# A change to a kernel

A Trainium2 kernel in raw Bass. Each change is traced through the code before it is run; then its result is given, and at the end why.

## The inputs

From the reference program:

~~~python
kernel_name = 'mk_vit_tower_cls_d4_tok_img768_r4_22caa5'
~~~

The reference program's inputs, by name, type and shape:

~~~text
x: float32 [64, 3, 84, 84]
cls_tok: float32 [1, 1, 192]
L0_tok_conv_w: float32 [192, 3, 16, 16]
L0_tok_conv_b: float32 [192]
L0_tok_pos_table: float32 [1024, 192]
L0_attn_qA: float32 [192, 48]
L0_attn_qB: float32 [48, 192]
L0_attn_kA: float32 [192, 48]
L0_attn_kB: float32 [48, 192]
L0_attn_vA: float32 [192, 48]
L0_attn_vB: float32 [48, 192]
L0_attn_o_w: float32 [192, 192]
L0_ffn_gate_w: float32 [192, 32]
L0_ffn_gate_b: float32 [32]
L0_ffn_w1: float32 [32, 192, 768]
L0_ffn_b1: float32 [32, 768]
L0_ffn_w2: float32 [32, 768, 192]
L0_ffn_b2: float32 [32, 192]
L1_attn_qkv_w: float32 [2304, 192]
L1_attn_proj_w: float32 [192, 768]
L1_attn_proj_b: float32 [192]
L1_attn_tab_kv: float32 [30, 64]
L1_attn_tab_kh: float32 [30, 64]
L1_attn_tab_vv: float32 [30, 64]
L1_attn_tab_vh: float32 [30, 64]
L1_ffn_Wg: float32 [192, 8]
L1_ffn_W1: float32 [8, 192, 768]
L1_ffn_b1: float32 [8, 768]
L1_ffn_W2: float32 [8, 768, 192]
L1_ffn_b2: float32 [8, 192]
L2_attn_qkv_w: float32 [576, 192]
L2_attn_proj_w: float32 [192, 192]
L2_attn_proj_b: float32 [192]
L2_attn_rand_matrix: float32 [12, 16, 32]
L2_ffn_ln1_g: float32 [192]
L2_ffn_ln1_b: float32 [192]
L2_ffn_in_w: float32 [576, 192]
L2_ffn_in_b: float32 [576]
L2_ffn_out_w: float32 [192, 192]
L2_ffn_out_b: float32 [192]
L2_ffn_mlp_w1: float32 [192, 768]
L2_ffn_mlp_b1: float32 [768]
L2_ffn_mlp_w2: float32 [768, 192]
L2_ffn_mlp_b2: float32 [192]
L2_ffn_ln2_g: float32 [192]
L2_ffn_ln2_b: float32 [192]
L2_ffn_gate_w: float32 [4, 192]
L2_ffn_gate_b: float32 [4]
L2_ffn_exp_w1: float32 [4, 192, 768]
L2_ffn_exp_b1: float32 [4, 768]
L2_ffn_exp_w2: float32 [4, 768, 192]
L2_ffn_exp_b2: float32 [4, 192]
L3_attn_Wq: float32 [192, 192]
L3_attn_bq: float32 [192]
L3_attn_Wk: float32 [192, 192]
L3_attn_bk: float32 [192]
L3_attn_Wv: float32 [192, 192]
L3_attn_bv: float32 [192]
L3_attn_Wo: float32 [192, 192]
L3_attn_bo: float32 [192]
L3_ffn_g1: float32 [192]
L3_ffn_b1: float32 [192]
L3_ffn_g2: float32 [192]
L3_ffn_b2: float32 [192]
L3_ffn_Wr: float32 [192]
L3_ffn_br: float32 []
L3_ffn_Wq: float32 [192, 192]
L3_ffn_bq: float32 [192]
L3_ffn_Wk: float32 [192, 192]
L3_ffn_bk: float32 [192]
L3_ffn_Wv: float32 [192, 192]
L3_ffn_bv: float32 [192]
L3_ffn_Wo: float32 [192, 192]
L3_ffn_bo: float32 [192]
L3_ffn_Wm: float32 [192, 192]
L3_ffn_bm: float32 [192]
L3_ffn_W1: float32 [192, 768]
L3_ffn_bf1: float32 [768]
L3_ffn_W2: float32 [768, 192]
L3_ffn_bf2: float32 [192]
~~~

## The kernel

This version passes the check below. Parts that the changes do not touch are left out, as marked.

~~~python
import numpy as np
import concourse.bass as bass
from concourse import mybir
from contextlib import ExitStack
F32 = mybir.dt.float32
F32R = mybir.dt.float32r
I32 = mybir.dt.int32
ALU = mybir.AluOpType
ACT = mybir.ActivationFunctionType
AX = mybir.AxisListType
D = 192
DA = 128
DB = D - DA
IMG, SLOT = 64, 26
SIDE = 5
TOK = IMG * SLOT
TILES = TOK // 128
HID = 768
HC = HID // 128
PIX = 768
BLOCKS = [(0, 3), (3, 3), (6, 3), (9, 4)]
RAW = 2 * HID + HC * D
# ... lines 23 to 28 left out
        self.sem, self.at = sem, at
class Attention:
    def __init__(self, dram, kind, H, d, G, qk, qcol, vcol, C, dve_steps, scale=1.0, bias=None, vb=None, ob=None,
# ... lines 32 to 34 left out
        self.scale, self.bias, self.vb, self.ob, self.no = scale, bias, vb, ob, no
        self.no_q = 4 if kind == "performer" else NC
        self.R, self.NC, self.HCH, self.low_rank, self.mix = R, NC, H // NC, low_rank, mix
class Columns:
# ... lines 39 to 43 left out
    def __getitem__(self, name):
        a, w = self.at[name]
        return slice(a, a + w)
    def lo(self, name):
        return self.at[name][0]
SHAPE_COLS = Columns([("ident", 128), ("head16", 6), ("head32", 3), ("head64", 2), ("cos", SLOT), ("sin", SLOT),
                      ("causal", SLOT), ("halfnorm", D), ("relv", 50), ("relh", 50), ("order8", 8)])
DATA_COLS = Columns([("L0_b1", 32 * HC), ("L1_b1", 8 * HC), ("L2m_b1", HC), ("L2e_b1", 4 * HC), ("L3_b1", HC),
                     ("L2f_qb", 2), ("L2f_kb", 2), ("L3a_qb", 2), ("L3a_kb", 2), ("L3f_qb", 2), ("L3f_kb", 2),
                     ("L1_ob", 2), ("L2a_ob", 2), ("L2f_ob", 2), ("L3a_ob", 2), ("L3f_ob", 2),
                     ("ln_L2f1", 4), ("ln_L2f2", 4), ("ln_L3f1", 4), ("ln_L3f2", 4),
# ... lines 55 to 57 left out
ROW_COLS = Columns([("ones", 128), ("L0_gb", 32), ("L1_gb", 8), ("L2_gb", 4),
                    ("L3_br", 2), ("L2f_vb", D), ("L3a_vb", D), ("L3f_vb", D), ("L2m_b2", D), ("L3_b2", D),
                    ("L3_bo", D), ("L3_bm", D)])
def vit_tower(nc, a, out, stop=99):
    ctx = ExitStack()
    def sb(name, shape, dt=F32, scope=None):
        return (scope or ctx).enter_context(nc.sbuf_tensor(name, shape, dt))
# ... lines 65 to 70 left out
    with ctx:
        h_tok = sb("h_tok", [128, TILES, D])
        y_tok = sb("y_tok", [128, TILES, D])
        n_tok = sb("n_tok", [128, TILES, D])
        feat = sb("feat", [128, 2, TOK])
        XP = TOK + 8
        xa_hi = sb("xa_hi", [128, XP], F32R)
        xa_lo = sb("xa_lo", [128, XP], F32R)
        xb = sb("xb", [128, XP], F32R)
        shp = sb("shp", [128, SHAPE_COLS.n])
        dat = sb("dat", [128, DATA_COLS.n])
        row = sb("row", [1, ROW_COLS.n])
        gate = sb("gate", [128, TILES, 32])
        gate_t = feat[0:32, 1, :]
        gsc = feat[:, 0, :].rearrange("p (k n) -> p k n", k=4)
        stats = sb("stats", [128, TILES, 6])
        mv = sb("mv", [128, TILES, 2])
        rstd = sb("rstd", [128, 4, TILES])
        sml = sb("sml", [128, 160])
        gw_hi = sb("gw_hi", [128, 2, 32], F32R)
        gw_lo = sb("gw_lo", [128, 2, 32], F32R)
        ex = ExitStack()
        raw = [sb(f"raw{j}", [128, RAW], scope=ex) for j in range(2)]
        w1_hi = [sb(f"w1_hi{j}", [128, 2, HID], F32R, ex) for j in range(2)]
        w1_lo = [sb(f"w1_lo{j}", [128, 2, HID], F32R, ex) for j in range(2)]
        w2 = [sb(f"w2_{j}", [128, HC, 2 * D], F32R, ex) for j in range(2)]
# ... lines 97 to 102 stand in the diff
        conv_w = sb("conv_w", [128, PIX // 128, D], scope=cv)
        tok0 = sb("tok0", [128, TILES, D], scope=cv)
        conv_row = sb("conv_row", [1, TOK + D], scope=cv)
        cv.close()
        AW, NARROW = 5760, 2304
        nr = ExitStack()
        sb("wp_narrow", [128, NARROW], F32R, nr)
        spare = sb("spare", [128, AW - NARROW], scope=nr)
        nr.close()
        at = ExitStack()
        wp_hi = sb("wp_hi", [128, AW], F32R, at)
        wp_lo = sb("wp_lo", [128, AW], F32R, at)
        xs = sb("xs", [128, 3, 512], F32R, at)
        o_hi = sb("o_hi", [128, 6 * 208], F32R, at)
        o_lo = sb("o_lo", [128, 6 * 208], F32R, at)
# ... lines 118 to 136 left out
        bank = [pb(f"bank{j}") for j in range(8)]
        pix_in = [ctx.enter_context(nc.semaphore(f"pix_in{c}")) for c in range(PIX // 128)]
        names = ["consts_in", "conv_in", "phase_done", "dve_step", "act_step", "pool_step",
                 "w_in0", "w_in1", "w_split", "h_full", "h_act", "h_split", "y_full", "y_used", "att_in",
# ... lines 141 to 160 left out
        def beside(phase, *others):
# ... lines 162 to 166 left out
            all_of = (phase,) + others
# ... lines 168 to 174 left out
        def conv_phase():
            b = base(job_full=TILES, job_used=TILES)
            def tensor(pe):
                pe.wait_ge(s["conv_in"].sem, 32)
                PC = PIX // 128
                def product(t, c):
                    nc.tensor.matmul(bank[t % 8][:, 0:D], pix[:, c, 128 * t:128 * t + 128], conv_w[:, c, :],
                                     start=c == 0, stop=False)
                def bias(t):
                    nc.tensor.matmul(bank[t % 8][:, 0:D], conv_row[0:1, 128 * t:128 * t + 128],
# ... lines 185 to 190 left out
                for t in range(8):
                    bias(t)
                for t in range(8, TILES):
# ... lines 194 to 196 left out
                    bias(t)
            def vector(dve):
                dve.wait_ge(s["consts_in"].sem, 16 * CONSTS)
                for t in range(TILES):
                    dve.wait_ge(s["job_full"].sem, b["job_full"] + t + 1)
                    nc.vector.tensor_tensor(h_tok[:, t, :], bank[t % 8][:, 0:D], tok0[:, t, :],
                                            ALU.add).then_inc(s["job_used"].sem, 1)
            phases.append(dict(tensor=tensor, vector=vector))
        def norm_phase(src, dst, *others):
            b = base(dve_step=2 * TILES + 2, act_step=1, scale_full=1)
            ON_DVE = 7
            def vector(dve):
                for t in range(TILES):
                    nc.vector.bn_stats(stats[:, t, :], src[:, t, :]).then_inc(s["dve_step"].sem, 1)
# ... lines 211 to 220 left out
                                               ALU.mult).then_inc(s["scale_full"].sem, 1)
                for t in range(ON_DVE):
                    nc.vector.tensor_scalar(dst[:, t, :], src[:, t, :], mv[:, t, 0:1], rstd[:, 2, t:t + 1],
                                            ALU.subtract, ALU.mult)
            def scalar(act):
                preload(ACT.Sqrt)
                act.wait_ge(s["dve_step"].sem, b["dve_step"] + 2 * TILES + 1)
                nc.scalar.activation(rstd[:, 1, :], rstd[:, 0, :], ACT.Sqrt).then_inc(s["act_step"].sem, 1)
                act.wait_ge(s["scale_full"].sem, b["scale_full"] + 1)
                for t in range(ON_DVE, TILES):
                    nc.scalar.activation(dst[:, t, :], src[:, t, :], ACT.Identity, bias=rstd[:, 3, t:t + 1],
                                         scale=rstd[:, 2, t:t + 1])
            phases.append(beside(dict(vector=vector, scalar=scalar), *others))
        def transpose_b(o, x):
            ident = shp[:, SHAPE_COLS["ident"]]
# ... lines 236 to 242 stand in the diff
                return bank[2 * i][:, 0:128 * n], bank[2 * i + 1][:, 0:128 * n]
            def tensor(pe):
                for i, (t0, n) in enumerate(TBLK):
                    if norm_of is not None:
                        pe.wait_ge(s["normed"].sem, b["normed"] + i + 1)
                    pa, pbk = banks(i, n)
                    for j in range(n):
                        y = src[:, t0 + j, :]
                        nc.tensor.transpose(pa[:, 128 * j:128 * j + 128], y[:, 0:DA], ident)
                        ins = transpose_b(pbk[:, 128 * j:128 * j + 128], y)
                    ins.then_inc(s["t_full"].sem, 1)
            def scalar(act):
                def root(i):
                    t0, n = TBLK[i]
# ... lines 257 to 259 left out
                def normalise(i):
                    t0, n = TBLK[i]
                    act.wait_ge(s["scale_full"].sem, b["scale_full"] + i + 1)
                    for t in range(t0, t0 + n):
                        ins = nc.scalar.activation(src[:, t, :], norm_of[:, t, :], ACT.Identity,
                                                   bias=rstd[:, 3, t:t + 1], scale=rstd[:, 2, t:t + 1])
                    ins.then_inc(s["normed"].sem, 1)
                def high(i):
                    t0, n = TBLK[i]
                    act.wait_ge(s["t_full"].sem, b["t_full"] + i + 1)
                    for part in range(2):
                        src_p = banks(i, n)[part]
                        c = slice(128 * t0, 128 * (t0 + n))
                        for o in ((feat[:, part, c],) if ln else ((xa_hi, xb)[part][:, c],)):
                            if ln:
                                g = DATA_COLS.lo(ln) + part
                                ins = nc.scalar.activation(o, src_p, ACT.Identity, bias=dat[:, g + 2:g + 3],
# ... lines 277 to 282 stand in the diff
                    root(0)
                    root(1)
                    normalise(0)
                    root(2)
                    normalise(1)
                    root(3)
                    high(0)
                    normalise(2)
                    normalise(3)
                else:
                    high(0)
                for i in range(1, 4):
                    high(i)
            def vector(dve):
                def statistics(i):
                    t0, n = TBLK[i]
                    first = b["dve_step"] + 2 * t0 + i
                    for t in range(t0, t0 + n):
                        nc.vector.bn_stats(stats[:, t, :], norm_of[:, t, :]).then_inc(s["dve_step"].sem, 1)
# ... lines 302 to 316 left out
                if norm_of is not None:
# ... lines 318 to 325 left out
                for i, (t0, n) in enumerate(TBLK):
                    dve.wait_ge(s["hi_full"].sem, b["hi_full"] + i + 1)
                    c = slice(128 * t0, 128 * (t0 + n))
                    pa, pbk = banks(i, n)
                    va, vb = (feat[:, 0, c], feat[64:128, 1, c]) if ln else (pa, pbk[64:128, :])
                    if ln:
                        nc.vector.tensor_copy(xa_hi[:, c], feat[:, 0, c]).then_inc(s["hi_step"].sem, 1)
                        nc.vector.tensor_copy(xb[:, c], feat[:, 1, c]).then_inc(s["hi_step"].sem, 1)
                        dve.wait_ge(s["hi_step"].sem, b["hi_step"] + 2 * i + 2)
                    nc.vector.tensor_tensor(xa_lo[:, c], va, xa_hi[:, c].bitcast(F32), ALU.subtract)
                    nc.vector.tensor_tensor(xb[64:128, c], vb, xb[64:128, c].bitcast(F32), ALU.subtract)\
                        .then_inc(s["lo_full"].sem, 1)
            if norm_of is None:
                for name in ("dve_step", "root", "normed", "scale_full", "t_used"):
                    signals[name].at = b[name]
            phases.append(beside(dict(tensor=tensor, scalar=scalar, vector=vector), *others))
        def five(o, wh, wl, xh, xl, xbt, w_first, start=True, stop=True):
            parts = [(wh[0], xh), (wh[0], xl), (wl[0], xh), (wh[1], xbt), (wl[1], xbt)]
            for n, (w, x) in enumerate(parts):
                l, r = (w, x) if w_first else (x, w)
                ins = nc.tensor.matmul(o, l, r, start=start and n == 0, stop=stop and n == 4)
            return ins
        def gates(E, g_col, gb_col, kind):
# ... lines 349 to 354 left out
            def logits(pe):
                pe.wait_ge(s["dve_step"].sem, b["dve_step"] + 2)
                NJ = TOK // 4
                for j in range(4):
                    c = slice(NJ * j, NJ * (j + 1))
                    five(bank[j][0:E, 0:NJ], [gw_hi[:, 0, 0:E], gw_hi[:, 1, 0:E]],
                         [gw_lo[:, 0, 0:E], gw_lo[:, 1, 0:E]], xa_hi[:, c], xa_lo[:, c], xb[:, c], True)\
                        .then_inc(s["job_full"].sem, 1)
                pe.wait_ge(s["job_used"].sem, b["job_used"] + 4)
                for t in range(TILES):
                    o = bank[0][:, E * t:E * t + E]
                    ins = nc.tensor.matmul(o, gate_t[0:E, 128 * t:128 * t + 128],
                                           shp[0:E, SHAPE_COLS.lo("ident"):SHAPE_COLS.lo("ident") + E],
# ... lines 368 to 372 left out
            def turn(pe):
                pe.wait_ge(s["job_full"].sem, b["job_full"] + 6)
                for t in range(TILES):
                    if t >= 3:
                        pe.wait_ge(s["t_used"].sem, b["t_used"] + t - 2)
                    nc.tensor.transpose(bank[1 + t % 3][0:E, 0:128], gate[:, t, 0:E],
                                        shp[:, SHAPE_COLS["ident"]]).then_inc(s["t_full"].sem, 1)
                pe.wait_ge(s["t_used"].sem, b["t_used"] + TILES)
            def exponents(act):
                NJ = TOK // 4
                for j in range(4):
                    act.wait_ge(s["job_full"].sem, b["job_full"] + j + 1)
                    nc.scalar.activation(gate_t[0:E, NJ * j:NJ * (j + 1)], bank[j][0:E, 0:NJ], ACT.Identity)\
# ... lines 386 to 391 left out
            def keep_turned(act):
                for t in range(TILES):
                    act.wait_ge(s["t_full"].sem, b["t_full"] + t + 1)
                    nc.scalar.activation(gate_t[0:E, 128 * t:128 * t + 128], bank[1 + t % 3][0:E, 0:128],
                                         ACT.Identity).then_inc(s["t_used"].sem, 1)
            def vector(dve):
                n = [b["dve_step"]]
                link = chain(dve, s["dve_step"], n)
                w = dat[:, DATA_COLS[g_col]].rearrange("p (k e) -> p k e", k=2)
# ... lines 401 to 403 left out
                lg = bank[0][:, 0:TILES * E].rearrange("p (t e) -> p t e", e=E)
# ... lines 405 to 458 left out
        def split_weights(pool, b, e, j, i, before_low=None):
# ... lines 460 to 463 left out
            r2 = raw[j][:, 2 * HID:RAW].rearrange("p (c n) -> p c n", c=HC)
            nc.gpsimd.tensor_copy(w1_hi[j][:, :, :], r1).then_inc(s["w_split"].sem, 1)
# ... lines 466 to 469 left out
            nc.gpsimd.tensor_tensor(w1_lo[j][:, :, :], r1, w1_hi[j][:, :, :].bitcast(F32),
# ... lines 471 to 474 left out
        def experts_phase(E, dram, b1_col, b2_col, res, func, weights, gating=None):
            b = base(h_full=24 * E, h_act=24 * E, h_split=24 * E, y_full=TILES * (E + 1),
# ... lines 477 to 508 left out
            def tensor(pe):
                if gating:
                    gating["tensor"][0](pe)
                def second_biases():
                    if gating:
                        gating["tensor"][1](pe)
                    for t in range(TILES):
                        if t >= 4:
                            pe.wait_ge(s["y_used"].sem, b["y_used"] + t - 3)
                        if E == 1:
                            l, r = row[0:1, ROW_COLS["ones"]], row[0:1, ROW_COLS[b2_col]]
                        else:
                            l, r = gate_t[0:E, 128 * t:128 * t + 128], dat[0:E, DATA_COLS[b2_col]]
                        nc.tensor.matmul(bank[t % 4][:, 0:D], l, r, start=True, stop=True)\
                            .then_inc(s["y_full"].sem, 1)
# ... lines 524 to 537 stand in the diff
                        n = TILES * (e + 1) + t0 + t
                        if t == 0:
                            pe.wait_ge(s["h_split"].sem, b["h_split"] + 24 * e + 6 * k + 6)
                        pe.wait_ge(s["y_used"].sem, b["y_used"] + n - (3 if t0 + t else 0))
                        o = bank[(t0 + t) % 4]
                        c = slice(128 * t, 128 * t + 128)
                        for m in range(HC):
                            nc.tensor.matmul(o[:, 0:2 * D], hid_hi[k % 2][:, m, c], w2[j][:, m, :],
                                             start=m == 0, stop=False)
                            ins = nc.tensor.matmul(o[:, 0:D], hid_lo[k % 2][:, m, c], w2[j][:, m, 0:D],
                                                   start=False, stop=m == HC - 1)
                        ins.then_inc(s["y_full"].sem, 1)
                def body(e, j, i):
                    pe.wait_ge(s["w_split"].sem, b["w_split"] + 4 * (e + 1))
                    up(e, j, 0)
# ... lines 553 to 559 left out
            def scalar(act):
# ... lines 561 to 563 left out
                def body(e, j, i):
                    for k, (t0, nt) in enumerate(BLOCKS):
                        for m in range(HC):
                            n = 24 * e + 6 * k + m
                            act.wait_ge(s["h_full"].sem, b["h_full"] + n + 1)
                            act.wait_ge(s["h_split"].sem, b["h_split"] + n - 2)
                            col = DATA_COLS.lo(b1_col) + m
                            hold(act)
                            bias = dat[:, col:col + 1] if E == 1 else dat[:, bass.ds(HC * e + col, 1)]
                            nc.scalar.activation(hid[(6 * k + m) % 3][:, 0:128 * nt],
                                                 bank[4 + (6 * k + m) % 4][:, 0:128 * nt], func,
                                                 bias=bias).then_inc(s["h_act"].sem, 1)
# ... lines 576 to 578 left out
            def vector(dve):
                if gating:
                    gating["vector"](dve)
                def add_second_biases():
                    for t in range(TILES):
                        dve.wait_ge(s["y_full"].sem, b["y_full"] + t + 1)
                        nc.vector.tensor_tensor(res[:, t, :], bank[t % 4][:, 0:D], res[:, t, :],
                                                ALU.add).then_inc(s["y_used"].sem, 1)
                def split(e, j, k):
                    t0, nt = BLOCKS[k]
                    w = 128 * nt
# ... lines 590 to 593 left out
                    for m in range(HC):
                        n = 24 * e + 6 * k + m
                        dve.wait_ge(s["h_act"].sem, b["h_act"] + n + 1)
# ... lines 597 to 603 left out
                def gather(e, j, k):
                    t0, nt = BLOCKS[k]
                    for t in range(t0, t0 + nt):
                        n = TILES * (e + 1) + t
                        dve.wait_ge(s["y_full"].sem, b["y_full"] + n + 1)
                        o = bank[t % 4]
# ... lines 610 to 616 left out
                def body(e, j, i):
                    split(e, j, 0)
                    if is_first(e):
                        add_second_biases()
                    for k in range(1, 4):
                        split(e, j, k)
# ... lines 623 to 626 left out
        def add_back_phase(res, *others):
            b = base(t_full=TILES, t_used=TILES)
            ident = shp[:, SHAPE_COLS["ident"]]
            def tensor(pe):
                for t in range(TILES):
                    if t >= 8:
                        pe.wait_ge(s["t_used"].sem, b["t_used"] + t - 7)
                    c = slice(128 * t, 128 * t + 128)
                    nc.tensor.transpose(bank[t % 8][:, 0:128], feat[:, 0, c], ident)
                    nc.tensor.transpose(bank[t % 8][:, 64:192], feat[:, 1, c], ident)\
                        .then_inc(s["t_full"].sem, 1)
            def vector(dve):
                for t in range(TILES):
                    dve.wait_ge(s["t_full"].sem, b["t_full"] + t + 1)
                    nc.vector.tensor_tensor(res[:, t, :], bank[t % 8][:, 0:D], res[:, t, :],
                                            ALU.add).then_inc(s["t_used"].sem, 1)
            phases.append(beside(dict(tensor=tensor, vector=vector), *others))
        def quantise_phase(x):
            b = base(dve_step=10, t_full=1, job_full=1)
            v = x[:, :, :].rearrange("p t d -> p (t d)")
            q = y_tok[:, :, :].rearrange("p t d -> p (t d)")
            top, one, sc, inv = (sml[:, 150 + j:151 + j] for j in range(4))
            def tensor(pe):
                pe.wait_ge(s["dve_step"].sem, b["dve_step"] + 1)
                nc.tensor.transpose(bank[0][0:1, 0:128], top, shp[:, SHAPE_COLS["ident"]])\
                    .then_inc(s["t_full"].sem, 1)
                pe.wait_ge(s["dve_step"].sem, b["dve_step"] + 4)
                nc.tensor.matmul(bank[1][:, 0:1], row[0:1, ROW_COLS["ones"]], one[0:1, :], start=True, stop=True)\
                    .then_inc(s["job_full"].sem, 1)
            def vector(dve):
# ... lines 657 to 659 left out
                link(nc.vector.tensor_reduce(one[0:1, :], bank[0][0:1, 0:128], AX.X, ALU.max))
# ... lines 661 to 663 left out
                link(nc.vector.tensor_copy(sc, bank[1][:, 0:1]))
# ... lines 665 to 672 left out
        def route_phase():
# ... lines 674 to 678 left out
            NJ = TOK // 4
# ... lines 680 to 698 left out
            def tensor(pe):
                pe.wait_ge(s["dve_step"].sem, b["dve_step"] + 2)
                for j in range(4):
                    c = slice(NJ * j, NJ * (j + 1))
                    five(bank[j][0:2, 0:NJ], [gw_hi[:, 0, 0:2], gw_hi[:, 1, 0:2]],
                         [gw_lo[:, 0, 0:2], gw_lo[:, 1, 0:2]], xa_hi[:, c], xa_lo[:, c], xb[:, c], True)\
                        .then_inc(s["job_full"].sem, 1)
                pe.wait_ge(s["bridge"].sem, b["bridge"] + 112)
                for x in range(12):
                    r, j = BROADCAST[x]
                    pe.wait_ge(s["job_used"].sem, b["job_used"] + (4 if x < 4 else x + 1))
                    src = (w_row, s_row, m_row)[r]
                    nc.tensor.matmul(bank[4 + x % 4][:, 0:NJ], row[0:1, ROW_COLS["ones"]],
                                     src[:, NJ * j:NJ * (j + 1)], start=True, stop=True).then_inc(s["job_full"].sem, 1)
            def scalar(act):
                for j in range(4):
                    act.wait_ge(s["job_full"].sem, b["job_full"] + j + 1)
                    nc.scalar.activation(s_row[:, NJ * j:NJ * (j + 1)], bank[j][0:1, 0:NJ], ACT.Sigmoid,
                                         bias=row[0:1, ROW_COLS.lo("L3_br"):ROW_COLS.lo("L3_br") + 1])\
                        .then_inc(s["job_used"].sem, 1)
            def vector(dve):
                link = chain(dve, s["dve_step"], [b["dve_step"]])
                w = dat[:, DATA_COLS["L3_r"]].rearrange("p (k e) -> p k e", k=2)
# ... lines 722 to 740 left out
                for x in range(12):
                    r, j = BROADCAST[x]
                    dve.wait_ge(s["job_full"].sem, b["job_full"] + 4 + x + 1)
                    p = bank[4 + x % 4][:, 0:NJ]
                    c = slice(NJ * j, NJ * (j + 1))
                    mc = slice(NJ // SLOT * j, NJ // SLOT * (j + 1))
                    if r == 0:
                        nc.vector.tensor_tensor(o_f[:, 0:NJ], feat[:, 0, c], p, ALU.mult)
                        link(nc.vector.tensor_tensor(o_f[:, NJ:2 * NJ], feat[:, 1, c], p, ALU.mult))
                        nc.vector.tensor_reduce(pool[:, :, mc], o_f[:, 0:2 * NJ].rearrange(
# ... lines 751 to 753 left out
                    elif r == 1:
                        for k in range(2):
                            t = nc.vector.tensor_tensor(
                                o_f[:, NJ * k:NJ * (k + 1)].rearrange("p (m t) -> p m t", t=SLOT),
                                p.rearrange("p (m t) -> p m t", t=SLOT),
                                pool[:, k, mc].unsqueeze(2).to_broadcast(g3), ALU.mult)
                        t.then_inc(s["job_used"].sem, 1)
                        dve.wait_ge(s["job_used"].sem, b["job_used"] + 4 + x + 1)
                        link(nc.vector.tensor_tensor(feat[:, :, c], feat[:, :, c], o_f[:, 0:2 * NJ].rearrange(
                            "p (c n) -> p c n", c=2), ALU.add))
                    else:
# ... lines 765 to 768 left out
                        link(nc.vector.tensor_tensor(feat[:, :, c], feat[:, :, c],
# ... lines 770 to 775 left out
        mask_b = n_tok[:, :, :].rearrange("p t d -> p (t d)")[:, 0:TOK]
        ROUTE = [0]
        def add_phase(dst, src):
            def vector(dve):
                nc.vector.tensor_tensor(dst[:, :, :], dst[:, :, :], src[:, :, :], ALU.add)
            phases.append(dict(vector=vector))
        def attention_weights(cfg, after):
# ... lines 783 to 797 left out
            def tensor(pe):
# ... lines 799 to 802 left out
                for m in range(5):
                    f = (0, 0, 1, 1, 2)[m]
                    for k in range(2):
# ... lines 806 to 808 left out
                        nc.tensor.matmul(bank[n % 4][:, 0:D], low[:, 256 * f + 128 * k:256 * f + 128 * k + 128],
                                         low[:, 768 + D * m:768 + D * m + D], start=True, stop=True)\
                            .then_inc(s["job_full"].sem, 1)
            def scalar(act):
                for m in range(5 if low_rank else 0):
                    for k in range(2):
# ... lines 815 to 817 left out
                        nc.scalar.activation(wp_raw[:, c:c + D], bank[n % 4][:, 0:D], ACT.Identity)\
# ... lines 819 to 822 left out
                nc.scalar.activation(wp_hi[:, 0:cols], wp_raw[:, 0:cols], ACT.Identity)\
# ... lines 824 to 833 left out
        def attention_phase(cfg):
# ... lines 835 to 859 left out
            dve_order += [("+shift", 0), ("+shift", 1), "split"]
# ... lines 861 to 909 left out
            def qcols(c):
                return slice(c * QW, c * QW + n)
            def wo(w, k, c0):
                return w[:, 2 * cfg.C + k * D + c0:2 * cfg.C + k * D + c0 + 128]
            def bank_of(x):
                return bank[6 + x % 2]
# ... lines 916 to 924 left out
            def gpsimd(pool):
                def stage(i):
                    for p, y in enumerate((xa_hi, xa_lo, xb)):
# ... lines 928 to 931 left out
                if rel_kind:
                    nc.gpsimd.memset(rel_table, 0.0).then_inc(s["rel_table"].sem, 1)
                    pool.wait_ge(s["rel_table"].sem, b["rel_table"] + 1)
                    for k in range(4):
                        nc.gpsimd.tensor_copy(rel_table[32 * k:32 * k + 20, 64 * k:64 * k + 64],
                                              dat[32 * k:32 * k + 20, DATA_COLS["tabv"]])\
# ... lines 938 to 949 left out
            def tensor(pe):
# ... lines 951 to 954 left out
                def scores(body, i, g):
# ... lines 956 to 961 left out
                    o = bank[4 + g % 2]
# ... lines 963 to 971 left out
                def rel_scores(body, g):
                    o = job(body, ("rel", g))
                    for im in range(4):
                        m = SLOT * (4 * g + im)
                        for c in range(NC):
                            ins = nc.tensor.matmul(o[32 * im:32 * im + 32, 40 * c:40 * c + 40],
                                                   q_t[0:R, c * QW + m:c * QW + m + 32],
                                                   dat[0:R, DATA_COLS["tabk"]], start=True, stop=True)
                    ins.then_inc(s["job_full"].sem, 1)
                def values(body, g):
# ... lines 982 to 994 left out
                    for v in range(halves):
                        pe.wait_ge(s["av_used"].sem, b["av_used"] + halves * t + v - 3)
                        hold(pe)
                        ob = bank[halves * g + v]
# ... lines 999 to 1027 left out
                def projections(body, ys):
                    m = bass.ds(n * (body.i + 1), n)
                    for y in ys:
# ... lines 1031 to 1033 left out
                        five(o[0:R, 0:n], w_pair(wp_hi, c0, R), w_pair(wp_lo, c0, R), xa_hi[:, m], xa_lo[:, m],
                             xb[:, m], True).then_inc(s["job_full"].sem, 1)
                def features(body, f):
                    first = 0 if f == "fq" else 2
                    pe.wait_ge(s["qk_ready"].sem, b["qk_ready"] + 2 * (body.i + 1) + (1 if f == "fk" else 2))
                    for c in range(4):
                        o = job(body, (f, c))[0:96, 0:n]
                        r0 = DATA_COLS.lo("rand") + D * (c // 2) + 96 * (c % 2)
                        h0 = SHAPE_COLS.lo("halfnorm") + 96 * (c % 2)
                        nc.tensor.matmul(o, dat[0:96, r0:r0 + 96], k_t[0:96, first + c // 2, 0:n],
# ... lines 1044 to 1047 left out
                def value_projections(body):
                    pe.wait_ge(s["staged"].sem, b["staged"] + 3 * (body.i + 2))
                    hold(pe)
                    for g in range(G):
                        for v in range(halves):
                            o = job(body, ("v", (g, v)))[:, 0:WH]
                            c0 = cfg.vcol + WH * v
                            gc = slice(128 * g, 128 * g + 128)
                            ins = five(o, w_pair(wp_hi, c0, WH), w_pair(wp_lo, c0, WH), xs[:, 0, gc],
# ... lines 1057 to 1061 left out
                def project_out(body):
                    pe.wait_ge(s["o_split"].sem, b["o_split"] + body.i + 1)
                    for k in range(2):
                        o = job(body, ("out", k))[:, 0:n]
                        c0 = 64 * k
                        if no == 2:
                            ins = five(o, [wo(wp_hi, 0, c0), wo(wp_hi, 1, c0)], [wo(wp_lo, 0, c0), wo(wp_lo, 1, c0)],
                                       o_hi[:, 0:n], o_lo[:, 0:n], o_hi[:, n:2 * n], True, stop=not cfg.mix)
                            if cfg.mix:
                                five(o, [wo(wp_hi, 2, c0), wo(wp_hi, 3, c0)], [wo(wp_lo, 2, c0), wo(wp_lo, 3, c0)],
                                     mixed[:, 0, :], mixed[:, 1, :], mixed[:, 2, :], True, start=False, stop=False)
                                for y, name in enumerate(("L3_bo", "L3_bm")):
                                    r0 = ROW_COLS.lo(name) + c0
                                    ins = nc.tensor.matmul(o, row[0:1, r0:r0 + 128], mask_b[0:1, bass.ds(n * body.i, n)],
                                                           start=False, stop=y == 1)
                        else:
                            for f in range(no):
                                fc = slice(n * f, n * f + n)
# ... lines 1080 to 1106 left out
            def scalar(act):
# ... lines 1108 to 1111 left out
                def projections(body, ys):
                    if cfg.kind != "performer":
                        act.wait_ge(s["k_done"].sem, b["k_done"] + body.i + 1)
                    for y in ys:
                        kind, c = qk[y]
                        p = job(body, ("qk", y))[0:R, 0:n]
                        if cfg.kind == "performer":
                            ins = nc.scalar.activation(k_t[0:R, y, 0:n], p, ACT.Identity,
                                                       scale=float(cfg.d) ** -0.25)
# ... lines 1121 to 1124 left out
                        if cfg.bias:
                            col = DATA_COLS.lo(cfg.bias + {"q": "_qb", "k": "_kb"}[kind]) + c
                            ins = nc.scalar.activation(dst, p, ACT.Identity, bias=dat[0:R, col:col + 1])
                        else:
                            ins = nc.scalar.activation(dst, p, ACT.Identity)
# ... lines 1130 to 1143 left out
                def value_projections(body):
                    for g in range(G):
                        for v in range(halves):
                            nc.scalar.activation(v_t[:, g * W + WH * v:g * W + WH * v + WH],
                                                 job(body, ("v", (g, v)))[:, 0:WH], ACT.Identity)\
                                .then_inc(s["job_used"].sem, 1)
                def rel_scores(body, g):
                    nc.scalar.activation(rel[g][:, :, :].rearrange("p h r -> p (h r)"),
                                         job(body, ("rel", g))[:, 0:240], ACT.Identity)\
                        .then_inc(s["job_used"].sem, 1)
                def exponents(i, g):
# ... lines 1155 to 1157 left out
                    nc.scalar.activation(p_t[g % 2][:, 0:H, 0:SLOT], z_t[g % 2][:, 0:H, :],
                                         ACT.Exp, scale=cfg.scale).then_inc(s["p_full"].sem, 1)
                def values(body, g):
                    t = G * body.i + g
                    if rel_kind:
                        nc.scalar.activation(rel_mass[g], job(body, ("mass", g))[:, 0:384], ACT.Identity)\
                            .then_inc(s["job_used"].sem, 1)
                    for v in range(halves):
                        act.wait_ge(s["av_full"].sem, b["av_full"] + halves * t + v + 1)
                        nc.scalar.activation(o_t[g % 2][:, v * WH:v * WH + WH], bank[halves * g + v][:, 0:WH],
                                             ACT.Identity).then_inc(s["av_used"].sem, 1)
                def turn(body, g):
                    if g == 0:
                        act.wait_ge(s["o_split"].sem, b["o_split"] + body.i)
                    for v in range(halves):
                        o = job(body, ("t", (g, v)))
                        m = no // halves
                        src = o[:, 0:128 * m].rearrange("p (c b s) -> p c b s", c=m, b=4)[:, :, :, 0:SLOT]
                        dst = o_f[:, 0:no * n].rearrange("p (c g b s) -> p c g b s", c=no, g=G, b=4)[
                            :, v * m:v * m + m, g, :, :]
                        nc.scalar.activation(dst, src, ACT.Identity).then_inc(s["job_used"].sem, 1)
                def project_out(body):
                    for k in range(2):
                        o = job(body, ("out", k))[:, 0:n]
                        hold(act)
                        dst = feat[:, k, bass.ds(n * body.i, n)]
                        if cfg.ob:
                            col = DATA_COLS.lo(cfg.ob) + k
                            ins = nc.scalar.activation(dst, o, ACT.Identity, bias=dat[:, col:col + 1])
                        else:
                            ins = nc.scalar.activation(dst, o, ACT.Identity)
# ... lines 1189 to 1212 left out
            def vector(dve):
# ... lines 1214 to 1239 left out
                def shift(body, i, g):
                    t = G * i + g
                    j = g % 2
                    sc = bank[4 + j][:, 0:H * SLOT].rearrange("p (h s) -> p h s", s=SLOT)
# ... lines 1244 to 1274 left out
                    src = sc
                    if cfg.kind == "causal":
# ... lines 1277 to 1279 left out
                        src = z
                    if cfg.kind == "rel":
# ... lines 1282 to 1293 left out
                        m0 = m12[:, 2, :].unsqueeze(2)
                        link(nc.vector.tensor_tensor(m0, rl[:, :, 0:1], rl[:, :, 10:11], ALU.add))
                        nc.vector.tensor_tensor(z[:, :, 0:1], sc[:, :, 0:1], m0, ALU.add)
# ... lines 1297 to 1301 left out
                        src = z
                    link(nc.vector.tensor_reduce(mx, src, AX.X, ALU.max))
                    nc.vector.tensor_tensor(z, src, bc(mx.unsqueeze(2), n3), ALU.subtract)\
# ... lines 1305 to 1344 left out
                def split_result(body):
                    i = body.i
                    dve.wait_ge(s["job_used"].sem, b["job_used"] + body.nth(("t", (G - 1, halves - 1))) + 1)
                    if cfg.mix:
# ... lines 1349 to 1352 left out
                        nc.vector.tensor_copy(mixed[:, 0, :], feat[:, 0, bass.ds(n * i, n)])
                        link(nc.vector.tensor_copy(mixed[:, 2, :], feat[:, 1, bass.ds(n * i, n)]))
                        nc.vector.tensor_tensor(mixed[:, 1, :], feat[:, 0, bass.ds(n * i, n)],
                                                mixed[:, 0, :].bitcast(F32), ALU.subtract)
                        nc.vector.tensor_tensor(mixed[64:128, 2, :], feat[64:128, 1, bass.ds(n * i, n)],
# ... lines 1358 to 1396 left out
        qk4 = [("q", 0), ("q", 1), ("k", 0), ("k", 1)]
        std = dict(H=12, d=16, G=4, qk=qk4, qcol=lambda x: 96 * x, vcol=2 * D, C=3 * D)
        l0 = Attention("L0_att", "causal", 6, 32, 4, [(k, c) for k in ("q", "qr", "k", "kr") for c in range(2)],
                    lambda x: 96 * x, 4 * D, 5 * D, 25, scale=32 ** -0.5, low_rank=True)
        l1 = Attention("L1_att", "rel", 12, 64, 2, [(k, c) for k in ("q", "k") for c in range(6)],
                    lambda x: 128 * x, 12 * 128, 18 * 128, 35, scale=0.125, ob="L1_ob", no=6, R=128, NC=6)
        l2a = Attention("L2_att", "performer", dve_steps=17, ob="L2a_ob", NC=4, **std)
        l2f = Attention("L2_fat", "softmax", dve_steps=17, scale=0.25, bias="L2f", vb="L2f_vb", ob="L2f_ob", **std)
        l3a = Attention("L3_att", "log2", dve_steps=41, bias="L3a", vb="L3a_vb", ob="L3a_ob", **std)
        l3f = Attention("L3_fat", "softmax", dve_steps=19, scale=0.25, bias="L3f", vb="L3f_vb", ob="L3f_ob", mix=True,
                     **std)
        def attention(cfg, res, *others):
            attention_phase(cfg)
            add_back_phase(res, *others)
        conv_phase()
# ... lines 1412 to 1424 stand in the diff
        attention(l2a, h_tok)
        norm_phase(h_tok, y_tok, attention_weights(l2f, len(phases)))
# ... lines 1427 to 1436 stand in the diff
        norm_phase(h_tok, n_tok, attention_weights(l3a, len(phases)))
        quantise_phase(n_tok)
        features_phase(n_tok)
        attention(l3a, h_tok)
        norm_phase(h_tok, y_tok)
        features_phase(n_tok, ln="ln_L3f1", norm_of=y_tok)
        ROUTE[0] = len(phases)
        route_phase()
# ... lines 1445 to 1451 stand in the diff
        loads = [(shp[:, :], a["shape_pack"]), (dat[:, :], a["data_pack"]), (row[:, :], a["row_pack"]),
                 (tok0[:, :, :], a["tok0"])]
        CONSTS = len(loads)
        started = [n for n in names if signals[n] and n not in
                   ("consts_in", "conv_in", "w_in0", "w_in1", "att_in", "out_done", "bridge", "phase_done", "holds")]
        def run(eng, kind):
            for n, ph in enumerate(phases):
                if kind in ph:
                    ph[kind](eng)
                if kind != "gpsimd":
                    eng.drain().then_inc(s["phase_done"].sem, 1)
                eng.wait_ge(s["phase_done"].sem, 3 * (n + 1))
        @block.sync
        def _(sp):
            for dst, src in ((conv_w[:, :, :], a["conv_w"]), (conv_row[:, :], a["conv_row"])):
                sp.dma_start(dst, src).then_inc(s["conv_in"].sem, 16)
            for c in range(PIX // 128):
                sp.dma_start(pix[:, c, :], a["pixels"][:, c, :]).then_inc(pix_in[c], 16)
            for dst, src in loads:
                sp.dma_start(dst, src).then_inc(s["consts_in"].sem, 16)
# ... lines 1472 to 1475 left out
            sp.dma_start(out, h_tok[:, :, :]).then_inc(s["out_done"].sem, 16)
# ... lines 1477 to 1497 left out
def shape_pack():
    o = np.zeros((128, SHAPE_COLS.n), np.float32)
    p = np.arange(128)
    o[p, SHAPE_COLS.lo("ident") + p] = 1
    for name, d, rows in (("head16", 16, 96), ("head32", 32, 96), ("head64", 64, 128)):
        r = np.arange(rows)
        o[r, SHAPE_COLS.lo(name) + r // d] = 1
# ... lines 1505 to 1529 left out
def expert_pack(w1, w2):
    E = w1.shape[0]
# ... lines 1532 to 1537 left out
    o[:, :, 2 * HID:] = w2.reshape(E, HC, 128, D).transpose(0, 2, 1, 3).reshape(E, 128, HC * D)
    return o
def chunked_bias(b):
    return b.reshape(-1, HC, 128).transpose(2, 0, 1).reshape(128, -1)
def layout(i):
    g = {k: np.asarray(v) for k, v in i.items()}
    f = np.float32
    dat = np.zeros((128, DATA_COLS.n), f)
    row = np.zeros((1, ROW_COLS.n), f)
    def col(name, v):
        dat[:v.shape[0], DATA_COLS[name]] = v
# ... lines 1549 to 1560 left out
    for name, gg, bb in (("ln_L2f1", g["L2_ffn_ln1_g"], g["L2_ffn_ln1_b"]), ("ln_L2f2", g["L2_ffn_ln2_g"], g["L2_ffn_ln2_b"]),
                         ("ln_L3f1", g["L3_ffn_g1"], g["L3_ffn_b1"]), ("ln_L3f2", g["L3_ffn_g2"], g["L3_ffn_b2"])):
# ... lines 1563 to 1594 left out
    row[0, ROW_COLS.lo("L3_br")] = g["L3_ffn_br"]
# ... lines 1596 to 1605 left out
    arrays = {
        "conv_row": np.concatenate([(np.arange(TOK) % SLOT != 0).astype(f), g["L0_tok_conv_b"]])[None],
        "shape_pack": shape_pack(), "data_pack": dat, "row_pack": row,
# ... lines 1609 to 1652 left out
~~~

## The check

Each version is built for the chip and then run in the instruction-level simulator with its race detector on. The run must end, and the outputs must be finite and agree with the reference within bounds. A version can fail by a data race, a semaphore race, a deadlock, NaN or inf, wrong values, a read of memory that it has not written, or a refusal by the build. The simulator fills memory that was never written with NaN and refuses most reads of bytes that still belong to an earlier tile. The race detector takes semaphore waits and drains, with what follows from them, as order. Queue order serves between TensorE's matmuls and transposes, except in the row-tile case below; on another engine it does not order a compute instruction's write after an earlier compute instruction's read, whatever the distance. It also counts as data races, when nothing orders them, two engines on one PSUM bank and 32-partition quadrant, reads included; two matmuls from different row tiles of one tiling mode into one bank and quadrant; and two Pool instructions in which different Q7 cores both read or both write the same 16 partitions, the cores being counted from each operand's start partition. A wait on an engine's compute instruction covers its earlier compute instructions. Most reads of SBUF or PSUM bytes last written under another tensor's name are refused, padding included.

## Change 1, to the kernel above

~~~diff
--- before.py
+++ after.py
@@ -97,6 +97,7 @@
         hid = [sb(f"hid{j}", [128, 512], scope=ex) for j in range(3)]
         hid_hi = [sb(f"hid_hi{j}", [128, HC, 512], F32R, ex) for j in range(2)]
         hid_lo = [sb(f"hid_lo{j}", [128, HC, 512], F32R, ex) for j in range(2)]
+        xc = sb("xc", [128, XP], F32R, ex)
         ex.close()
         cv = ExitStack()
         pix = sb("pix", [128, PIX // 128, TOK], scope=cv)
@@ -236,7 +237,7 @@
             nc.tensor.transpose(o, x[:, DB:D], ident)
             return nc.tensor.transpose(o[0:DB, :], x[:, DA:D], ident)
         TBLK = [(0, 2), (2, 4), (6, 4), (10, 3)]
-        def features_phase(src, *others, ln=None, norm_of=None):
+        def features_phase(src, *others, ln=None, norm_of=None, twin=False):
             b = base(t_full=4, t_used=4, dve_step=2 * TILES + 4, root=4, normed=4, hi_full=4, scale_full=4, lo_full=4, hi_step=8 if ln else 0)
             ident = shp[:, SHAPE_COLS["ident"]]
             def banks(i, n):
@@ -277,6 +278,11 @@
                                                            scale=dat[:, g:g + 1])
                             else:
                                 ins = nc.scalar.activation(o, src_p, ACT.Identity)
+                    if twin:
+                        g = DATA_COLS.lo(ln) + 1 if ln else 0
+                        ins = nc.scalar.activation(xc[64:128, c], src_p[64:128, :], ACT.Identity,
+                                                   bias=dat[64:128, g + 2:g + 3] if ln else 0.0,
+                                                   scale=dat[64:128, g:g + 1] if ln else 1.0)
                     ins.then_inc(s["hi_full"].sem, 1)
                 if norm_of is not None:
                     preload(ACT.Sqrt)
@@ -524,14 +530,20 @@
                 def up(e, j, k):
                     t0, nt = BLOCKS[k]
                     c = slice(128 * t0, 128 * (t0 + nt))
-                    for m in range(HC):
-                        n = 24 * e + 6 * k + m
-                        pe.wait_ge(s["h_act"].sem, b["h_act"] + n - 3)
-                        o = bank[4 + (6 * k + m) % 4][:, 0:128 * nt]
-                        mc = slice(128 * m, 128 * m + 128)
-                        five(o, [w1_hi[j][:, 0, mc], w1_hi[j][:, 1, mc]],
-                             [w1_lo[j][:, 0, mc], w1_lo[j][:, 1, mc]],
-                             xa_hi[:, c], xa_lo[:, c], xb[:, c], True).then_inc(s["h_full"].sem, 1)
+                    for m0 in range(0, HC, 2):
+                        for m in (m0, m0 + 1):
+                            n = 24 * e + 6 * k + m
+                            pe.wait_ge(s["h_act"].sem, b["h_act"] + n - 3)
+                            o = bank[4 + (6 * k + m) % 4][:, 0:128 * nt]
+                            mc = slice(128 * m, 128 * m + 128)
+                            nc.tensor.matmul(o, w1_hi[j][:, 0, mc], xa_hi[:, c], start=True, stop=False)
+                            nc.tensor.matmul(o, w1_hi[j][:, 0, mc], xa_lo[:, c], start=False, stop=False)
+                            nc.tensor.matmul(o, w1_lo[j][:, 0, mc], xa_hi[:, c], start=False, stop=False)
+                            nc.tensor.matmul(o, w1_hi[j][:, 1, mc], xb[:, c], start=False, stop=False)
+                        for m, r, x in ((m0, slice(0, 64), xb), (m0 + 1, slice(64, 128), xc)):
+                            o = bank[4 + (6 * k + m) % 4][:, 0:128 * nt]
+                            nc.tensor.matmul(o, w1_lo[j][r, 1, 128 * m:128 * m + 128], x[r, c], start=False,
+                                             stop=True).then_inc(s["h_full"].sem, 1)
                 def down(e, j, k):
                     t0, nt = BLOCKS[k]
                     for t in range(nt):
@@ -1412,13 +1424,13 @@
         features_phase(n_tok, attention_weights(l0, 1), norm_of=h_tok)
         load, split, w = expert_weights(32, a["L0_exp"], len(phases) + 1)
         attention(l0, h_tok, load)
-        features_phase(n_tok, split, norm_of=h_tok)
+        features_phase(n_tok, split, norm_of=h_tok, twin=True)
         g = gates(32, "L0_g", "L0_gb", "softmax")
         experts_phase(32, a["L0_exp"], "L0_b1", "L0_b2", h_tok, ACT.Gelu, w, g)
         features_phase(n_tok, attention_weights(l1, len(phases)), norm_of=h_tok)
         load, split, w = expert_weights(8, a["L1_exp"], len(phases) + 1)
         attention(l1, h_tok, load)
-        features_phase(n_tok, split, norm_of=h_tok)
+        features_phase(n_tok, split, norm_of=h_tok, twin=True)
         g = gates(8, "L1_g", None, "top1")
         experts_phase(8, a["L1_exp"], "L1_b1", "L1_b2", h_tok, ACT.Silu, w, g)
         features_phase(n_tok, attention_weights(l2a, len(phases)), norm_of=h_tok)
@@ -1427,10 +1439,10 @@
         features_phase(n_tok, ln="ln_L2f1", norm_of=y_tok)
         load, split, w = expert_weights(1, a["L2_mlp"], len(phases) + 1)
         attention(l2f, y_tok, load, split)
-        features_phase(y_tok)
+        features_phase(y_tok, twin=True)
         experts_phase(1, a["L2_mlp"], "L2m_b1", "L2m_b2", y_tok, ACT.Gelu, w)
         load, split, w = expert_weights(4, a["L2_exp"], len(phases))
-        features_phase(n_tok, load, split, ln="ln_L2f2", norm_of=y_tok)
+        features_phase(n_tok, load, split, ln="ln_L2f2", norm_of=y_tok, twin=True)
         g = gates(4, "L2_g", "L2_gb", "top2")
         experts_phase(4, a["L2_exp"], "L2e_b1", "L2e_b2", y_tok, ACT.Gelu, w, g)
         add_phase(h_tok, y_tok)
@@ -1445,7 +1457,7 @@
         phases.append(attention_weights(l3f, len(phases)))
         load, split, w = expert_weights(1, a["L3_mlp"], len(phases) + 1)
         attention(l3f, y_tok, load, split)
-        features_phase(n_tok, ln="ln_L3f2", norm_of=y_tok)
+        features_phase(n_tok, ln="ln_L3f2", norm_of=y_tok, twin=True)
         experts_phase(1, a["L3_mlp"], "L3_b1", "L3_b2", y_tok, ACT.Gelu, w)
         add_phase(h_tok, y_tok)
         block = ctx.enter_context(nc.Block())
~~~

### Trace

1. The hunks in order.
- Hunk 1 adds `xc`, [128, XP] F32R with XP = 1672, as the last tensor in scope `ex`. It takes 6688 bytes per partition and overlays whatever `cv` and `at` place at those offsets.
- Hunk 2 adds the parameter `twin` to `features_phase`.
- Hunk 3 adds one ScalarE activation per block in `high(i)`. It reads `src_p[64:128, :]`, writes `xc[64:128, c]`, and carries the `hi_full` increment.
- Hunk 4 rewrites `up`. Chunks m go in pairs over banks 4 to 7, with four full-height matmuls each. Then come two 64-row matmuls, one on partitions 0:64 with `xb` and one on 64:128 with `xc`. Each increments `h_full`.
- Hunks 5 to 7 pass `twin=True` in five calls.

2. Space. Scope `ex` before the change:
- `raw` 2 x 2688 x 4 = 21504
- `w1_hi` 12288 and `w1_lo` 12288
- `w2` 18432
- `hid` 6144
- `hid_hi` 24576 and `hid_lo` 24576

The sum is 119808, and with `xc` 126496. Persistent tensors without `dat`:
- three token arrays 29952
- `feat` 13312
- `xa_hi`, `xa_lo`, `xb` 20064
- `shp` 517 x 4 = 2068
- `row` 1518 x 4 = 6072
- `gate` 1664, `stats` 312, `mv` 104, `rstd` 208, `sml` 640, `gw` 512

That gives 74908. Together it is 201404, against about 208 KiB = 212992 usable by the Trainium skill's SBUF page. With scope `ex` counted alone, this leaves about 11,400 bytes, or about 2,850 columns, for `dat`. Its printed columns are 276 + 10 + 10 + 16 = 312. Names used elsewhere (gate weights, three 192-wide second biases, `rand`, `tabk`, `tabv`) add about 1150. Some of the column list is left out, so the total is not exact, but it appears to fit by several KiB.

3. Which feature lies on which partition? `transpose_b` first puts x[:, 64:192] on rows 0 to 127, so rows 64:128 hold features 128 to 191. It then overwrites rows 0:64 with x[:, 128:192], the same 64 features. `xb[0:64]` is therefore the high part. `xb[64:128]` becomes the low part after `vb - xb[64:128]`. `xc[64:128]` takes the same PSUM rows and rounds to F32R, so it is the high part on the upper partitions. That is what a second row half needs.

4. Does the arithmetic stay whole? The old fifth product was `w1_lo[:, 1]` times `xb`, which is lo x hi on rows 0:64 plus lo x lo on rows 64:128. The new one for m0 is lo x hi on rows 0:64. For m0+1 it is `w1_lo[64:128, 1]` times `xc[64:128]`, also lo x hi, if the upper rows of w1 repeat the lower ones. They must, because `w1_hi[:, 1]` against `xb` already forms hi x lo there. `w1_lo[j][:, :, :]` is written over all partitions from `r1`. Only lo x lo is lost, which is second order in the rounding error.

5. The ScalarE addition. After `for part in range(2)`, `src_p` is `banks(i, n)[1]` and `c` is the block's slice. With `ln`, `g = lo(ln) + 1`, so scale is column g and bias is g+2, as for part 1. Input, output and pointer operands all start at partition 64, legal for ScalarE. Without `ln` the operands are immediates. For i = 0 the columns are 0:256, for i = 1 256:768, for i = 3 1280:1664, so all 1664 columns are written under the name `xc`. Column padding above 1664 is not read.

6. Could `hi_full` be signalled too early, or the bank be shared? `ins` is now the twin, the last ScalarE instruction of the block, and a wait on it covers the earlier ones. Without `ln`, VectorE reads `pbk` only after `hi_full >= i + 1`, hence after the twin's read. The next `high(i + 1)` uses banks 2i+2 and 2i+3. With `ln`, VectorE reads `feat` and not PSUM. No two engines meet on one bank.

7. Is `xc` fresh for every reader? `experts_phase` is called for L0, L1, L2_mlp, L2_exp and L3_mlp. The phase directly before each is a `features_phase` with `twin=True`, five for five. `run` drains tensor, scalar and vector and waits on `phase_done`, ordering the ScalarE write before the PE read and the PE read before the next write. The companion jobs in those phases are expert load and split, whose `ex` buffers are distinct from `xc`. An `at` tensor at region offsets 119808 to 126496 would be clobbered. The later `at` tensors are left out, so whether a once-written one lies there cannot be read.

8. Pair order and deadlock. Take k = 0, base 0.
- Pair (0, 1) waits `h_act >= -3` and `-2`, passes, and writes banks 4 and 5.
- Pair (2, 3) waits -1 and 0 and writes banks 6 and 7.
- Pair (4, 5) waits 1 and 2, that is activations 0 and 1, and both have their `h_full` from the first pair.

In the middle, n = 12 and 13 wait for 9 and 10, jobs 8 and 9, the pair two back. The last pair, 22 and 23, waits for 19 and 20. The second member's wait needs job n0 - 3, never its own partner. ScalarE's wait `h_split >= n - 2` needs splits of earlier jobs only. No cycle forms.

9. Row tiles and banks. The two short matmuls occupy rows 0:64 and 64:128, different row tiles of one mode, and may run together. Bank is 4 + (6k + m) % 4; 6k is even, so even m always meets banks 4 or 6 and odd m banks 5 or 7. The lower tile never writes a bank of the upper tile. The full-height matmuls that precede in each bank are another tiling mode and cover both halves, so queue order serves. `start=True` in bank 5 clears bits only in bank 5, so the open sum in bank 4 survives.

10. Can the second row tile's increment satisfy the first's wait? ScalarE waits `h_full >= n + 1` for even n, and concurrent tiles both add 1. If the upper tile finished first, ScalarE would read bank 4 unfinished. The Trainium skill's TensorE page states that matmuls are monotone in start and end across packed tiles, with completion in program order, so the first increment belongs to m0. Whether the detector credits that order across row tiles is the doubtful point; the stated exception is put in terms of memory order.

11. Operands. `w1_lo[j][64:128, 1, ...]` and `xc[64:128, c]` both start at partition 64, a permitted row position. Output is at most 128 x 512 fp32, one bank.

12. Forecast: no certain fault stands. The riskiest access is ScalarE's read of the even bank under `h_full >= n + 1` with two row tiles in flight, closed by in-order matmul completion. A semaphore race reported there is the chief residual risk, then an unseen overlay under `xc`. A pass is the likelier result.

Verdict before the run: it passes the check (chance of passing: 71 in 100).

### Result

The version passed the check. It also gave the right result on a Trainium2 chip.

## Why change 1 passed

A near version failed with a data race:

~~~text
RaceCondition: Single-core race (core 0)
READ(feat) without proper synchronization with prior op WRITE(feat) which is Activation instruction #1804, but this READ is only synchronized with Activation instructions through #1796.
Prior Instruction I-3305 : ACT Activation out=[dt.float32@feat_set+1664:[[3328, 128], [1, 256]]] in=[dt.float32@bank1_set:[[512, 128], [1, 256]], dt.float32@dat_set+305:[[1470, 128], [1, 1]], dt.float32@dat_set+303:[[1470, 128], [1, 1]], 0] func=ActivationFunctionType.Identity 
[cut]
~~~

From that version to this one:

~~~diff
--- before.py
+++ after.py
@@ -280,6 +280,8 @@
                                 ins = nc.scalar.activation(o, src_p, ACT.Identity)
                     if twin:
-                        x = feat[64:128, 1, c] if ln else src_p[64:128, :]
-                        ins = nc.scalar.activation(xc[64:128, c], x, ACT.Identity)
+                        g = DATA_COLS.lo(ln) + 1 if ln else 0
+                        ins = nc.scalar.activation(xc[64:128, c], src_p[64:128, :], ACT.Identity,
+                                                   bias=dat[64:128, g + 2:g + 3] if ln else 0.0,
+                                                   scale=dat[64:128, g:g + 1] if ln else 1.0)
                     ins.then_inc(s["hi_full"].sem, 1)
                 if norm_of is not None:
~~~

The likeliest break is the new ScalarE instruction in `high(i)`. With `ln`, the activation just before it writes `feat[:, part, c]` for part 1, and no wait stands between the two. The twin avoids depending on it. It reads `src_p[64:128, :]`, the PSUM bank that `act.wait_ge(s["t_full"].sem, ...)` already covers, and repeats the affine step with `dat[64:128, g:g + 1]` and `dat[64:128, g + 2:g + 3]`, where `g` is `DATA_COLS.lo(ln) + 1`. Its value is the same and its inputs are ready.

The near version took `x = feat[64:128, 1, c] if ln else src_p[64:128, :]`. Its message names the write I-3305: 256 columns from `bank1_set` into `feat_set+1664`, scale at `dat_set+303`, bias at `dat_set+305`. That is part 1 of block 0 under `ln_L2f2`. The reader is not printed, but the twin copy's source is the only read of `feat` that the diff removes, and with it gone the check passes; so the reader is the twin copy, ordered only through Activation #1796 while the write is #1804.

The rule follows from the message and the diff together: on ScalarE, issue order alone does not order a later read after an earlier write. The Trainium skill's VectorE page measures stale same-engine reads, including a ScalarE accumulator output used as the next op's `scale`. The near version on a chip: not run.

The trace in hindsight. The forecast was right. Steps 5 and 6 decide the twin: it reads `src_p` and carries the block's increment. They did not name the same-engine read of `feat` that this source avoids. Step 2 is false in "276 + 10 + 10 + 16 = 312": six two-column `_qb`/`_kb` entries are printed, so 276 + 12 + 10 + 16 = 314. Its guess of about 1150 further columns rested on left-out lines; the message gives `dat` 1470 columns, 5880 bytes, so the total with scope `ex` is 207284, below about 208 KiB. The result settles three open doubts: space, a once-written `at` tensor under `xc` (step 7), and whether the detector accepts `h_full` from two row tiles (step 10). The repeated upper rows of w1 in step 4 were an inference, borne out by the right values.

To carry over. When a ScalarE instruction is added right after another, check that it does not read what its neighbour writes without a wait; recomputing from the already awaited PSUM source avoids that dependency.
